# A change to a kernel

A Trainium2 kernel in raw Bass. Each change is traced through the code before it is run; then its result is given, and at the end why.

## The inputs

The reference program's inputs, by name, type and shape:

~~~text
x: float32 [16, 100, 512]
ctx_2048: float32 [16, 361, 512]
mask_1xSxS2_ff0: float32 [1, 100, 361]
L0_attn_w_q: float32 [512, 512]
L0_attn_w_k: float32 [512, 512]
L0_attn_w_v: float32 [512, 512]
L0_attn_w_o: float32 [512, 512]
L0_xattn_Wq: float32 [512, 2048]
L0_xattn_bq: float32 [2048]
L0_xattn_Wk: float32 [512, 512]
L0_xattn_bk: float32 [512]
L0_xattn_Wv: float32 [512, 512]
L0_xattn_bv: float32 [512]
L0_xattn_Wo: float32 [2048, 512]
L0_xattn_qn_w: float32 [128]
L0_xattn_kn_w: float32 [128]
L0_ffn_router_w: float32 [512, 8]
L0_ffn_router_b: float32 [8]
L0_ffn_expert_w: float32 [8, 512, 512]
L0_ffn_expert_b: float32 [8, 512]
L0_ffn_proj_w: float32 [512, 512]
L0_ffn_proj_b: float32 [512]
L0_ffn_norm_w: float32 [512]
~~~

## The kernel

This version passes the check below. Parts that the changes do not touch are left out, as marked.

~~~python
from contextlib import ExitStack
import concourse.bass as bass
from concourse import mybir
F32 = mybir.dt.float32
F32R = mybir.dt.float32r
U32 = mybir.dt.uint32
I32 = mybir.dt.int32
ALU = mybir.AluOpType
ACT = mybir.ActivationFunctionType
AX = mybir.AxisListType
P = 128
B, S, D = 16, 100, 512
DC = D // P
BIG = 3.0e38
LN_EPS = 1e-5
RMS_EPS = 1e-6
SH, SHD = 16, 32
SR = P // SHD
XH, XKV, XHD = 16, 4, 128
XG = XH // XKV
SE = 361
KC, KT = 3, 121
SEP = KC * KT
SEQ = SE + 1
# ... lines 25 to 30 stand in the diff
def wait(eng, sem, value):
    if not isinstance(value, int) or value > 0:
        eng.wait_ge(sem, value)
def product3(eng, out, lhi, llo, rhi, rlo, terms, first=True, last=True):
    mm = None
    n = 3 * len(terms)
    k = 0
    for c in terms:
        for l, r in ((lhi, rhi), (lhi, rlo), (llo, rhi)):
            mm = eng.matmul(out, lhsT=l(c), rhs=r(c), start=first and k == 0, stop=last and k == n - 1)
            k += 1
    return mm
def self_attention_phase(nc, sem, x_nat, xT, w_q, w_k, w_v, w_o, Wq, bq, qn_w, kn_w, causal, ident, x1_d, q_d):
    with ExitStack() as ctx:
        def sb(name, shape, dt=F32):
            return ctx.enter_context(nc.sbuf_tensor(name, shape, dt))
# ... lines 47 to 49 left out
        rms_eps_s = sb("a_rms_eps", [P, XG])
        ln_eps_s = sb("a_ln_eps", [P, 1])
# ... lines 52 to 56 left out
        stage = sb("a_stage", [P, 2, DC, D])
# ... lines 58 to 61 left out
        xTr = sb("a_xTr", [P, DC, 2 * S])
# ... lines 63 to 73 left out
        stat = sb("a_stat", [S, 6])
        mv = sb("a_mv", [S, 2])
        rstd = sb("a_rstd", [S, 1])
# ... lines 77 to 82 left out
        bank = [ctx.enter_context(nc.psum_tensor(f"a_bank{k}", [P, 512], F32)) for k in range(8)]
        s_bank = bank[0:SR]
        consts, w_raw, w_hi, w_lo = sem("a_consts"), [sem("a_w_raw0"), sem("a_w_raw1")], sem("a_w_hi"), sem("a_w_lo")
# ... lines 86 to 95 left out
        ysum, stat_set, mv_set, rstd_set, x1_rdy = sem("ysum"), sem("stat_set"), sem("mv_set"), sem("rstd_set"), sem("x1_rdy")
# ... lines 97 to 100 left out
        pieces = [(w_v, wvh[:], wvl[:]), (w_o, woh[:], wol[:])]
        pieces += [(Wq[n], Wqh[:, n], Wql[:, n]) for n in range(4)]
# ... lines 103 to 115 left out
        def _(sp):
            sp.dma_start(xTr[:], xT[0]).then_inc(xT_in, 16)
            sp.dma_start(causal_s[:], causal).then_inc(causal_in, 16)
            for dst, src, loaded in ((wk_s, w_k, wk_in), (wq_s, w_q, wq_in)):
                for m in range(DC):
                    sp.dma_start(dst[:, :, m * P:(m + 1) * P], src[:, :, m * P:(m + 1) * P]).then_inc(loaded[m], 16)
# ... lines 122 to 124 left out
            sp.dma_start(stage[:, 0], pieces[0][0]).then_inc(w_raw[0], 16)
            sp.dma_start(xs[:], x_nat[0]).then_inc(x_in, 16)
            sp.dma_start(stage[:, 1], pieces[1][0]).then_inc(w_raw[1], 16)
            sp.dma_start(bq_s[:], bq.partition_broadcast(S)).then_inc(bq_in, 16)
            def body(i, par, pair):
                is_int = isinstance(i, int)
                back, front = not (is_int and i == 0), not (is_int and i == B)
                if par == 0 and has_next(pair):
# ... lines 133 to 135 left out
                    sp.dma_start(xTr[:], xT[bass.ds(pair + 1, 1)].rearrange("a p c t -> p (a c) t")).then_inc(xT_in, 16)
                if not back:
                    for n in range(2, len(pieces)):
                        sp.wait_ge(w_lo, n - 1)
                        sp.dma_start(stage[:, n % 2], pieces[n][0]).then_inc(w_raw[n % 2], 16)
# ... lines 141 to 151 left out
            sp.wait_ge(x1_out, 16 * B)
            for slot in q_out:
                sp.wait_ge(slot, 16 * 2 * B)
        @block.tensor
        def _(pe):
# ... lines 157 to 185 left out
            def body(i, par, pair):
# ... lines 187 to 199 left out
                if front:
                    pe.wait_ge(xT_lo, pair + 1)
                    if is_int and i == 0:
                        pe.wait_ge(w_lo, 1)
# ... lines 204 to 256 left out
        def _(act):
# ... lines 258 to 260 left out
            def scaled_q(pair, half):
                act.wait_ge(qs_done, 2 * pair + half + 1)
                act.activation(qTs[:, 2 * half:2 * half + 2].rearrange("p c t -> p (c t)"), bank[half][:, 0:4 * S], ACT.Copy,
                               scale=float(SHD) ** -0.5).then_inc(qs_ev, 1)
# ... lines 265 to 267 left out
            def queries_hi(i, n):
                act.wait_ge(qT_done, 4 * (i - 1) + n + 1)
                wait(act, q_out[n % 2], 16 * (2 * (i - 1) + n // 2))
                act.activation(qo[:, n % 2, 0, :], bank[4 + n % 2][:, 0:XG * S], ACT.Copy,
                               scale=qkw_s[:, 3:4]).then_inc(qT_hi, 1)
# ... lines 273 to 277 left out
            def body(i, par, pair):
# ... lines 279 to 284 left out
                if front:
                    for r in range(SR):
                        act.wait_ge(t_rdy, 4 * i + r + 1)
                        for c in range(DC):
                            h = r * DC + c
                            e = act.activation(probs[:, r, c, :], probs[:, r, c, :], ACT.Exp, scale=-1.0,
                                               bias=nmax[:, h:h + 1], accum_out=psums[:, r, c:c + 1])
# ... lines 292 to 321 left out
        def _(dve):
            def split_lo(n):
                dve.wait_ge(w_hi, n + 1)
                dve.tensor_tensor(pieces[n][2], stage[:, n % 2], pieces[n][1].bitcast(F32),
                                  ALU.subtract).then_inc(w_lo, 1)
# ... lines 327 to 476 left out
def cross_attention_phase(nc, sem, ctxT, Wk, Wv, Wo, bk, bv, mask, ident, x1_d, q_d, x2_d):
    with ExitStack() as ctx:
        def sb(name, shape, dt=F32):
            return ctx.enter_context(nc.sbuf_tensor(name, shape, dt))
# ... lines 481 to 485 left out
        rms_eps_s = sb("b_rms_eps", [P, XG])
        ln_eps_s = sb("b_ln_eps", [P, 1])
        carry = sb("b_carry", [S, XG + 1])
        pcarry = sb("b_pcarry", [P, 16])
        stage = sb("b_stage", [P, 2, 2, D])
# ... lines 491 to 506 left out
        stat, mv, rstd = sb("b_stat", [S, 6]), sb("b_mv", [S, 2]), sb("b_rstd", [S, 1])
# ... lines 508 to 510 left out
        w_raw, w_hi, w_lo = [sem("b_w_raw0"), sem("b_w_raw1")], sem("b_w_hi"), sem("b_w_lo")
# ... lines 512 to 519 left out
        y_done, ysum, stat_set, mv_set = sem("b_y_done"), sem("b_ysum"), sem("b_stat_set"), sem("b_mv_set")
        rstd_set, x2_rdy, x1_in, x2_out = sem("b_rstd_set"), sem("x2_rdy"), sem("x1_in"), sem("x2_out")
        pieces = []
# ... lines 523 to 543 left out
        def _(sp):
            def load_ctx(jn, c):
# ... lines 546 to 549 left out
                src = ctxT[bass.ds(KC * jn + c, 1)].rearrange("a p c t -> p (a c) t")
                sp.dma_start(ctxr[:, c % 2], src).then_inc(ctx_in[c % 2], 16)
            def load_q(n, slot, free):
                wait(sp, s_done, free)
                src = q_d[bass.ds(n, 1)].rearrange("a p h t -> p (a h) t")
# ... lines 555 to 571 left out
            def body(j, par):
                first, last, past = kinds(j)
# ... lines 574 to 604 left out
        def _(pe):
# ... lines 606 to 658 left out
            def output(j, kv, heads=range(XG)):
# ... lines 660 to 663 left out
                mm = product3(pe, y_bank[0:S, :], lambda h: oTh[:, kv, h * S:(h + 1) * S],
                              lambda h: oTl[:, kv, h * S:(h + 1) * S], lambda h: Woh[:, XG * kv + h, :],
                              lambda h: Wol[:, XG * kv + h, :], heads, first=kv == 0 and heads[0] == 0,
                              last=kv == XKV - 1 and heads[-1] == XG - 1)
# ... lines 668 to 678 left out
            def body(j, par):
                first, last, past = kinds(j)
# ... lines 681 to 724 left out
        def _(act):
# ... lines 726 to 750 left out
            def body(j, par):
                first, last, past = kinds(j)
                for s in range(1 if past else 4):
# ... lines 754 to 764 left out
                    if before:
                        kv = (s + 3) % 4
                        act.wait_ge(o_done, n)
                        act.activation(oTh[:, kv, :], o_bank[:, 0:XG * S], ACT.Identity,
                                       bias=bv_s[:, kv:kv + 1]).then_inc(o_hi, 1)
# ... lines 770 to 778 left out
        def _(dve):
            def split_lo(n):
                dve.wait_ge(w_hi, n + 1)
                dve.tensor_tensor(pieces[n][2], stage[:, n % 2], pieces[n][1].bitcast(F32),
                                  ALU.subtract).then_inc(w_lo, 1)
            def key_squares(jn, c):
# ... lines 785 to 787 left out
                dve.tensor_tensor(kn[:, c % 2, :], key_bank(jn, c)[0:KT, :], bk_s[:], ALU.add).then_inc(k_ev, 1)
# ... lines 789 to 796 left out
            def key_norm(jn, c):
                dve.wait_ge(k_rs, 2 * (3 * jn + c + 1))
                k4 = kn[:, c % 2, :].rearrange("t (k d) -> t k d", k=XKV)
                dve.tensor_tensor(k4, k4, krs[:, c, :].unsqueeze(2).to_broadcast([KT, XKV, XHD]),
                                  ALU.mult).then_inc(k_rdy, 1)
            def keys_lo(jn, c, par):
                dve.wait_ge(kt_hi, 3 * jn + c + 1)
                cols = slice(c * KT, (c + 1) * KT)
                dve.tensor_tensor(kTl[:, par, :, cols],
                                  kv_bank[KEY_T_BANK[c]][:, 0:XKV * KT].rearrange("d (k t) -> d k t", k=XKV),
                                  kTh[:, par, :, cols].bitcast(F32), ALU.subtract).then_inc(kt_lo, 1)
            def values_lo(j, c):
                dve.wait_ge(v_hi, 3 * j + c + 1)
                dve.tensor_tensor(Vl[:, c, :], value_bank(j, c)[0:KT, :], Vh[:, c, :].bitcast(F32),
                                  ALU.subtract).then_inc(v_lo, 1)
            def probs_lo(n, c):
                dve.wait_ge(pt_hi, 3 * n + c + 1)
                dve.tensor_tensor(pTl[:, c, :], t_bank[c % 2][0:KT, 0:XG * S], pTh[:, c, :].bitcast(F32),
                                  ALU.subtract).then_inc(pt_lo, 1)
            def masked(j, s, h):
                dve.wait_ge(s_done, 16 * j + 4 * s + h + 1)
                dve.memset(carry[:, h:h + 1], 0.0)
                dve.tensor_tensor_reduce(out=probs[:, s % 2, h, 0:SE], in0=s_bank[h % 2][0:S, 0:SE], in1=mask_s[:],
                                         scale=-1.0, scalar=BIG, op0=ALU.add, op1=ALU.min,
# ... lines 821 to 825 left out
            dve.memset(rms_eps_s[:], XHD * RMS_EPS).then_inc(set_up, 1)
            dve.memset(ln_eps_s[:], LN_EPS).then_inc(set_up, 1)
# ... lines 828 to 845 left out
            def body(j, par):
                first, last, past = kinds(j)
                for s in range(1 if past else 4):
# ... lines 849 to 877 left out
                    if before:
                        kv = (s + 3) % 4
                        dve.wait_ge(o_hi, n)
                        dve.scalar_tensor_tensor(out=oTl[:, kv, :], in0=o_bank[:, 0:XG * S], scalar=bv_s[:, kv:kv + 1],
                                                 in1=oTh[:, kv, :].bitcast(F32), op0=ALU.add,
                                                 op1=ALU.subtract).then_inc(o_lo, 1)
# ... lines 884 to 894 left out
            def residual_norm(j):
                dve.wait_ge(x1_in, 16 * (j + 1))
                dve.wait_ge(y_done, j + 1)
                dve.tensor_tensor(y_s[:], y_bank[0:S, :], x1_s[:], ALU.add).then_inc(ysum, 1)
                dve.wait_ge(ysum, j + 1)
                dve.bn_stats(stat[:], y_s[:]).then_inc(stat_set, 1)
                dve.wait_ge(stat_set, j + 1)
                dve.memset(carry[:, XG:XG + 1], 0.0)
                dve.bn_aggr(mv[:], stat[:]).then_inc(mv_set, 1)
            def apply_norm(j):
                dve.wait_ge(rstd_set, 2 * (j + 1))
                dve.tensor_scalar(y_s[:], y_s[:], mv[:, 0:1], rstd[:, 0:1], ALU.subtract,
                                  ALU.mult).then_inc(x2_rdy, 1)
            over_batches(dve, body)
        @block.gpsimd
        def _(pool):
            def carry_wait(k):
                pool.tensor_tensor(pcarry[:, k:k + 1], half_s[:, 0:1], half_s[:, 0:1], ALU.add)
            def split_ctx(jn, c):
# ... lines 914 to 916 left out
                pool.tensor_scalar(ctxh[:, c], ctxr[:, c % 2], 1.0, 1.0, ALU.mult, ALU.mult).then_inc(ctx_hi, 1)
                pool.wait_ge(ctx_hi, 3 * jn + c + 1)
                pool.tensor_tensor(ctxl[:, c], ctxr[:, c % 2], ctxh[:, c].bitcast(F32),
                                   ALU.subtract).then_inc(ctx_lo, 1)
            def key_rsqrt(jn, c):
                k = 3 * jn + c
                pool.wait_ge(k_ss, k + 1)
                pool.tensor_tensor(krs[:, c, :], kss[:, c, :], rms_eps_s[0:KT, :], ALU.add).then_inc(k_rs, 1)
                pool.wait_ge(k_rs, 2 * k + 1)
                pool.tensor_tensor(krs[:, c, :], krs[:, c, :], half_s[0:KT, :], ALU.pow).then_inc(k_rs, 1)
            def normalise(j, s):
                n = 4 * j + s
                for h in range(XG):
# ... lines 930 to 933 left out
                    pool.tensor_scalar(p, p, rinv[:, s % 2, h:h + 1], 1.0, ALU.mult, ALU.mult).then_inc(p_rdy, 1)
# ... lines 935 to 939 left out
            def body(j, par):
                first, last, past = kinds(j)
                if not past:
                    normalise(j, 0)
                    if not last:
# ... lines 945 to 947 left out
                    if not last:
# ... lines 949 to 951 left out
                    if not last:
                        key_rsqrt(j + 1, 1)
                if not first:
                    pool.wait_ge(mv_set, j)
                    pool.tensor_tensor(rstd[:], mv[:, 1:2], ln_eps_s[0:S, :], ALU.add).then_inc(rstd_set, 1)
                    pool.wait_ge(rstd_set, 2 * j - 1)
                    pool.tensor_tensor(rstd[:], rstd[:], half_s[0:S, 0:1], ALU.pow).then_inc(rstd_set, 1)
                if not past:
                    if not last:
                        key_rsqrt(j + 1, 2)
                    normalise(j, 3)
            over_batches(pool, body)
def feed_forward_phase(nc, sem, x2_d, y_d, router_w, router_b, expert_w, expert_b, proj_w, proj_b, norm_w, route_c, ident, out):
    x2_f = x2_d.rearrange("b s d -> (b s) d")
    out_f = out.rearrange("b s d -> (b s) d")
    with ExitStack() as ctx:
        def sb(name, shape, dt=F32):
            return ctx.enter_context(nc.sbuf_tensor(name, shape, dt))
# ... lines 970 to 992 stand in the diff
        logit, dlogit, elogit, rank = [sb(f"c_{k}", [P, NT, E]) for k in ("logit", "dlogit", "elogit", "rank")]
        picked, counted, first, second = [sb(f"c_{k}", [P, NT, E]) for k in ("picked", "counted", "first", "second")]
        weight, place = sb("c_weight", [P, NT, E]), sb("c_place", [P, NT, E])
        lmax, wsum, winv = sb("c_lmax", [P, NT]), sb("c_wsum", [P, NT]), sb("c_winv", [P, NT])
# ... lines 997 to 1049 stand in the diff
            return flat[4 * k * P:4 * (k + 1) * P, :].rearrange("(t p) d -> p t d", p=P)
        def held(tile, k):
            return tile[0:rows(12), 12] if k == 3 else tile[:, 4 * k:4 * k + 4]
        block = ctx.enter_context(nc.Block())
        @block.sync
        def _(sp):
            sp.dma_start(x2t[:, 0:4], four_tiles(x2_f, 0)).then_inc(x2_in[0], 16)
            sp.dma_start(ident_s[:], ident).then_inc(ident_in, 16)
            sp.dma_start(rw_s[:], router_w).then_inc(rw_in, 16)
            for k in range(1, 4):
                sp.dma_start(held(x2t, k), four_tiles(x2_f, k)).then_inc(x2_in[k], 16)
# ... lines 1061 to 1083 stand in the diff
            sp.wait_ge(out_in, 16 * NT)
        @block.tensor
        def _(pe):
            def transpose_x2(t):
                if t % 4 == 0:
                    pe.wait_ge(x2_in[t // 4], 16)
                wait(pe, xt_ev, t - 1)
                n = rows(t)
                for c in range(DC):
                    mm = pe.transpose(t_bank[t % 2][:, c * P:c * P + n], x2t[0:n, t, c * P:(c + 1) * P], ident_s[0:n, 0:n])
                mm.then_inc(xt_done, 1)
            def logits(t):
                pe.wait_ge(xt_ev, t + 1)
                n = rows(t)
                for c in range(DC):
                    mm = pe.matmul(l_bank[0:n, t * E:(t + 1) * E], lhsT=xTr[:, t % 2, c, 0:n], rhs=rw_s[:, c, :],
# ... lines 1100 to 1112 left out
            pe.matmul(in_bank[:, 0:NT * E], lhsT=below_s, rhs=flat, start=True, stop=True)
            pe.matmul(all_bank[:, 0:NT * E], lhsT=ones_s[:], rhs=flat, start=True, stop=True).then_inc(cnt_done, 1)
            for k in range(2 * NT):
                t = k // 2
                pe.wait_ge(q_rdy, k + 1)
                n = rows(t)
                pe.matmul(tok_bank[:, 0:NJ], lhsT=Qs[0:n, k % 4, :], rhs=Zs[0:n, k % 4, :], start=k == 0,
                          stop=k == 2 * NT - 1).then_inc(tok_done, 1)
            def transpose_slots(j):
                pe.wait_ge(xg_in[j % 3], 16 * (j // 3 + 1))
# ... lines 1123 to 1142 stand in the diff
                    mm = pe.matmul(h_bank[j % 2][:], lhsT=xgh[:, j % 2, c, :], rhs=w[1], start=False, stop=c == DC - 1)
                mm.then_inc(h_done, 1)
            def transpose_combined(t):
                pe.wait_ge(c_rdy, t + 1)
                n = rows(t)
                for c in range(DC):
# ... lines 1149 to 1155 stand in the diff
                    transpose_combined(t + 1)
                pe.wait_ge(c_lo, t + 1)
# ... lines 1158 to 1173 stand in the diff
                wait(act, lg_done, t - 1)
                act.activation(xTr[:, t % 2, :, 0:n], t_bank[t % 2][:].rearrange("p (c t) -> p c t", c=DC)[:, :, 0:n],
                               ACT.Copy).then_inc(xt_ev, 1)
            for n in range(5):
                split_hi(n)
            act.wait_ge(route, 4)
            act.activation(elogit[:], dlogit[:], ACT.Exp).then_inc(exp_rdy, 1)
            for n in range(5, NP):
                split_hi(n)
            def slots_hi(j):
# ... lines 1184 to 1190 stand in the diff
                    slots_hi(j + 1)
# ... lines 1192 to 1201 stand in the diff
                act.activation(r_s[0:n, 0, t], r_s[0:n, 0, t], ACT.Copy, scale=w12[0:n, 0, t:t + 1]).then_inc(r_w1, 1)
            def combined_hi(t):
                n = rows(t)
                act.wait_ge(ct_done, t + 1)
                wait(act, p_done, t - 1)
                act.activation(cTh[:, t % 2, :, 0:n], t_bank[t % 2][:].rearrange("p (c t) -> p c t", c=DC)[:, :, 0:n],
                               ACT.Copy).then_inc(c_hi, 1)
            def square(t):
# ... lines 1210 to 1229 stand in the diff
                return a.unsqueeze(2).to_broadcast([P, NT, E])
            dve.memset(half_s, -0.5).then_inc(set_up, 1)
            dve.memset(rms_eps_s, D * RMS_EPS).then_inc(set_up, 1)
            dve.memset(ln_eps_s, LN_EPS).then_inc(set_up, 1)
            dve.memset(ones_s[:], 1.0).then_inc(set_up, 1)
            for k in range(2):
                dve.memset(run[k][:], 0.0).then_inc(set_up, 1)
                dve.memset(tend[k][:], 0.0).then_inc(set_up, 1)
            dve.memset(logit[:, NT - 1], 0.0).then_inc(set_up, 1)
# ... lines 1239 to 1241 left out
            n = rows(NT - 1)
            dve.tensor_tensor(logit[:, 0:NT - 1], l_bank[:, 0:(NT - 1) * E].rearrange("p (t e) -> p t e", e=E),
                              rb_s[:].unsqueeze(1).to_broadcast([P, NT - 1, E]), ALU.add).then_inc(route, 1)
            dve.tensor_tensor(logit[0:n, NT - 1], l_bank[0:n, (NT - 1) * E:NT * E], rb_s[0:n, :], ALU.add).then_inc(route, 1)
# ... lines 1246 to 1248 left out
            dve.tensor_tensor(dlogit[:], logit[:], over_experts(lmax[:]), ALU.subtract).then_inc(route, 1)
            mine = logit[:].unsqueeze(3).to_broadcast([P, NT, E, E])
            other = logit[:].unsqueeze(2).to_broadcast([P, NT, E, E])
# ... lines 1252 to 1254 left out
            dve.tensor_tensor(equal[:], equal[:], tri_s.rearrange("p (a b) -> p a b", a=E).unsqueeze(1).to_broadcast([P, NT, E, E]),
                              ALU.mult).then_inc(route, 1)
            dve.wait_ge(route, 7)
            dve.tensor_tensor(above[:], above[:], equal[:], ALU.add).then_inc(route, 1)
            dve.wait_ge(route, 8)
            dve.tensor_reduce(rank[:], above[:], AX.X, ALU.add).then_inc(route, 1)
# ... lines 1261 to 1264 left out
            dve.tensor_tensor(second[:], picked[:], first[:], ALU.subtract).then_inc(route, 1)
            dve.tensor_tensor(counted[:], picked[:], over_experts(valid_s), ALU.mult).then_inc(route, 1)
            dve.wait_ge(exp_rdy, 1)
            dve.tensor_tensor(weight[:], picked[:], elogit[:], ALU.mult).then_inc(route, 1)
            dve.wait_ge(route, 14)
            dve.tensor_reduce(wsum[:], weight[:], AX.X, ALU.add).then_inc(route, 1)
# ... lines 1271 to 1273 left out
            dve.tensor_tensor(weight[:], weight[:], over_experts(winv[:]), ALU.mult).then_inc(route, 1)
            dve.wait_ge(cnt_done, 1)
            dve.tensor_copy(run[0][:, 8:8 + NT], all_bank[:, 0:NT * E].rearrange("p (t e) -> p t e", e=E)).then_inc(route, 1)
            for k in range(4):
                old, new, d = run[k % 2], run[1 - k % 2], 1 << k
                dve.wait_ge(route, 18 + k)
                dve.tensor_tensor(new[:, 8:8 + NT], old[:, 8:8 + NT], old[:, 8 - d:8 - d + NT], ALU.add).then_inc(route, 1)
            dve.wait_ge(route, 22)
            count = run[0][:, 8 + NT - 1]
            dve.tensor_tensor(place[:], run[0][:, 7:7 + NT], in_bank[:, 0:NT * E].rearrange("p (t e) -> p t e", e=E),
                              ALU.add).then_inc(route, 1)
            ntile = cmp_s[:].rearrange("p a b -> p (a b)")[:, 0:E * NT].rearrange("p (e k) -> p e k", e=E)
            dve.tensor_tensor(ntile, count.unsqueeze(2).to_broadcast([P, E, NT]), thr_s.unsqueeze(1).to_broadcast([P, E, NT]),
                              ALU.is_gt).then_inc(route, 1)
            dve.wait_ge(route, 24)
            dve.tensor_reduce(tend[0][:, 4:4 + E], ntile, AX.X, ALU.add).then_inc(route, 1)
            for k in range(3):
                old, new, d = tend[k % 2], tend[1 - k % 2], 1 << k
                dve.wait_ge(route, 25 + k)
                dve.tensor_tensor(new[:, 4:4 + E], old[:, 4:4 + E], old[:, 4 - d:4 - d + E], ALU.add).then_inc(route, 1)
            dve.wait_ge(route, 28)
            tbase = tend[1][:, 3:3 + E].unsqueeze(1).to_broadcast([P, NT, E])
            for k, chosen in enumerate((first, second)):
                dve.tensor_tensor(elogit[:], chosen[:], place[:], ALU.mult).then_inc(route, 1)
                dve.tensor_tensor(dlogit[:], chosen[:], tbase, ALU.mult).then_inc(route, 1)
                dve.tensor_tensor(logit[:], chosen[:], weight[:], ALU.mult).then_inc(route, 1)
                dve.wait_ge(route, 31 + 6 * k)
                dve.tensor_reduce(q12[:, k], elogit[:], AX.X, ALU.add).then_inc(route, 1)
                dve.tensor_reduce(tb12[:, k], dlogit[:], AX.X, ALU.add).then_inc(route, 1)
                dve.tensor_reduce(w12[:, k], logit[:], AX.X, ALU.add).then_inc(route, 1)
# ... lines 1304 to 1306 left out
            dve.tensor_tensor(cmp_s[:], flat(q12[:]).unsqueeze(2).to_broadcast([P, 2 * NT, NT - 1]),
                              thr_s[:, 1:NT].unsqueeze(1).to_broadcast([P, 2 * NT, NT - 1]), ALU.is_ge).then_inc(route, 1)
            dve.wait_ge(route, 41)
            dve.tensor_reduce(flat(fl12[:]), cmp_s[:], AX.X, ALU.add).then_inc(route, 1)
            dve.wait_ge(route, 42)
            dve.scalar_tensor_tensor(out=flat(p12[:]), in0=flat(fl12[:]), scalar=-float(P), in1=flat(q12[:]), op0=ALU.mult,
                                     op1=ALU.add).then_inc(route, 1)
            dve.tensor_tensor(flat(t12[:]), flat(fl12[:]), flat(tb12[:]), ALU.add).then_inc(route, 1)
            dve.wait_ge(route, 44)
            for k in range(2 * NT):
                t, pick = k // 2, k % 2
                wait(dve, tok_done, k - 3)
                dve.tensor_scalar(Zs[:, k % 4], slot_s, t12[:, pick, t:t + 1], tokid_s[:, t:t + 1], ALU.is_equal, ALU.mult)
                dve.tensor_scalar(Qs[:, k % 4], iota_s, p12[:, pick, t:t + 1], None, ALU.is_equal).then_inc(q_rdy, 1)
            dve.scalar_tensor_tensor(out=flat(slot12[:]), in0=flat(t12[:]), scalar=float(P), in1=flat(p12[:]), op0=ALU.mult,
                                     op1=ALU.add).then_inc(route, 1)
            dve.tensor_tensor(te_cmp[:], slot_s[0:1, :].unsqueeze(2).to_broadcast([1, NJ, E]),
                              tend[1][0:1, 4:4 + E].unsqueeze(1).to_broadcast([1, NJ, E]), ALU.is_ge).then_inc(route, 1)
            dve.wait_ge(route, 46)
            dve.tensor_reduce(te_f[:], te_cmp[:], AX.X, ALU.add).then_inc(route, 1)
            dve.wait_ge(route, 47)
# ... lines 1328 to 1341 stand in the diff
                dve.wait_ge(h_done, j + 1)
                wait(dve, y_rdy, j - 1)
                dve.tensor_tensor(h_s[:, j % 2], h_bank[j % 2][:], eb_s[:, bass.ds(e, 1), :].rearrange("p a d -> p (a d)"),
                                  ALU.add).then_inc(h_rdy, 1)
            def combine(t):
                n = rows(t)
                dve.wait_ge(r_w1, t + 1)
                dve.scalar_tensor_tensor(out=r_s[0:n, 0, t], in0=r_s[0:n, 1, t], scalar=w12[0:n, 1, t:t + 1], in1=r_s[0:n, 0, t],
                                         op0=ALU.mult, op1=ALU.add).then_inc(c_rdy, 1)
            def combined_lo(t):
                n = rows(t)
                dve.wait_ge(c_hi, t + 1)
                dve.tensor_tensor(cTl[:, t % 2, :, 0:n], t_bank[t % 2][:].rearrange("p (c t) -> p c t", c=DC)[:, :, 0:n],
                                  cTh[:, t % 2, :, 0:n].bitcast(F32), ALU.subtract).then_inc(c_lo, 1)
# ... lines 1356 to 1436 stand in the diff
            for slot in y_out:
# ... lines 1438 to 1450 stand in the diff
    y_d = nc.dram_tensor("y_d", (NJ * P, D), F32, kind="Internal").ap()
    q_d = nc.dram_tensor("q_d", (B * XKV, P, 2, XG * S), F32, kind="Internal").ap()
    first = []
    def early_sem(name):
        first.append(nc.alloc_semaphore(name=name))
        return first[-1]
    with ExitStack() as ctx:
        def sem(name):
            return ctx.enter_context(nc.semaphore(name))
# ... lines 1460 to 1468 left out
        feed_forward_phase(nc, sem, x2_d, y_d, a["router_w"], a["router_b"], a["expert_w"], a["expert_b"],
                           a["proj_w"], a["proj_b"], a["norm_w"], a["route_c"], a["ident"], out)
def layouts(inputs):
    import numpy as np
    def chunks(w):
        return w.reshape(w.shape[0] // P, P, w.shape[1]).transpose(1, 0, 2)
    a = {k: np.asarray(v) for k, v in inputs.items()}
    x, context = a["x"], a["ctx_2048"]
    padded = np.zeros((B, SEP, D), context.dtype)
    padded[:, :SE] = context
    token = np.arange(NT)[None, :] * P + np.arange(P)[:, None]
    route_c = np.concatenate([
        np.triu(np.ones((P, P)), 1),
# ... lines 1482 to 1488 stand in the diff
    arrays = {
        "x": x,
        "xT": x.reshape(B // 2, 2, S, DC, P).transpose(0, 4, 3, 1, 2).reshape(B // 2, P, DC, 2 * S),
        "w_q": chunks(a["L0_attn_w_q"].T),
        "w_k": chunks(a["L0_attn_w_k"].T),
        "w_v": chunks(a["L0_attn_w_v"].T),
        "w_o": chunks(a["L0_attn_w_o"].T),
        "Wq": a["L0_xattn_Wq"].reshape(DC, P, XKV, XG * XHD).transpose(2, 1, 0, 3),
# ... lines 1497 to 1499 left out
        "causal": np.triu(np.full((S, S), -BIG, np.float32), 1),
        "ident": np.eye(P, dtype=np.float32),
        "ctxT": padded.reshape(B, KC, KT, DC, P).transpose(0, 1, 4, 3, 2).reshape(B * KC, P, DC, KT),
# ... lines 1503 to 1510 left out
        "expert_w": a["L0_ffn_expert_w"].reshape(E, DC, P, D).transpose(0, 2, 1, 3),
        "expert_b": a["L0_ffn_expert_b"],
        "proj_w": chunks(a["L0_ffn_proj_w"]),
        "proj_b": a["L0_ffn_proj_b"],
        "norm_w": a["L0_ffn_norm_w"],
        "route_c": route_c,
    }
    return {k: np.ascontiguousarray(v) for k, v in arrays.items()}
def kernel(**inputs):
# ... lines 1520 to 1524 left out
    out = nc.dram_tensor("out", (B, S, D), F32, kind="ExternalOutput").ap()
# ... lines 1526 to 1528 left out
~~~

## The check

Each version is built for the chip and then run in the instruction-level simulator with its race detector on. The run must end, and the outputs must be finite and agree with the reference within bounds. A version can fail by a data race, a semaphore race, a deadlock, NaN or inf, wrong values, a read of memory that it has not written, or a refusal by the build. The simulator fills memory that was never written with NaN and refuses most reads of bytes that still belong to an earlier tile.

## Change 1, to the kernel above

~~~diff
--- before.py
+++ after.py
@@ -25,6 +25,7 @@
 E = 8
 NT = 13
 NJ = 32
+X2T_PIECE = 12
 ROUTE_WIDTHS = (P, P, NJ, E * E, NT, NT, NT)
 ROUTE_COLS = sum(ROUTE_WIDTHS)
 ROUTE_SPANS = [(sum(ROUTE_WIDTHS[:k]), sum(ROUTE_WIDTHS[:k + 1])) for k in range(len(ROUTE_WIDTHS))]
@@ -970,23 +971,18 @@
         ident_s = sb("c_ident", [P, P])
         cst = sb("c_cst", [P, ROUTE_COLS])
         below_s, iota_s, slot_s, tri_s, thr_s, tokid_s, valid_s = [cst[:, a:b] for a, b in ROUTE_SPANS]
-        small = sb("c_small", [P, 9 * NT + 4])
+        small = sb("c_small", [P, 8 * NT + 4])
         half_s, rms_eps_s, ln_eps_s = small[:, 0:1], small[:, 1:2], small[:, 2:3]
         ss, rr, rstd = [[small[:, 4 + k * NT + t:5 + k * NT + t] for t in range(NT)] for k in range(3)]
         mv = [small[:, 4 + 3 * NT + 2 * t:6 + 3 * NT + 2 * t] for t in range(NT)]
         w12 = small[:, 4 + 5 * NT:4 + 7 * NT].rearrange("p (k t) -> p k t", k=2)
-        shift = [small[:, 4 + 7 * NT + t:5 + 7 * NT + t] for t in range(NT)]
+        stat = sb("c_stat", [P, NT, 6])
         rb_s = sb("c_rb", [P, E])
         rw_s = sb("c_rw", [P, DC, E])
         ones_s = sb("c_ones", [P, P])
-        x2a = sb("c_x2a", [P, 3, D])
-        with nc.sbuf_tensor("c_xTr", [P, 2, DC, P], F32) as xTr:
-            pass
-        pb_s, pbl = sb("c_pb", [1, D]), sb("c_pbl", [1, D], F32R)
+        xTr = sb("c_xTr", [P, 2, DC, P])
         xg = sb("c_xg", [P, 3, D])
-        with nc.sbuf_tensor("c_Q", [P, 4, P], F32) as Qs, nc.sbuf_tensor("c_Z", [P, 4, NJ], F32) as Zs:
-            pass
-        nw_s, ones_r = sb("c_nw", [P, D]), sb("c_ones_r", [1, P], F32R)
+        Qs, Zs = sb("c_Q", [P, 4, P]), sb("c_Z", [P, 4, NJ])
         tok_s = sb("c_tok", [P, NJ], U32)
         slot12 = sb("c_slot12", [P, 2, NT], U32)
         te_s = sb("c_te", [1, NJ], I32)
@@ -997,53 +993,56 @@
         run = [sb(f"c_run{k}", [P, 8 + NT, E]) for k in range(2)]
         tend = [sb(f"c_tend{k}", [P, 4 + E]) for k in range(2)]
         q12, tb12, fl12, p12, t12 = [sb(f"c_{k}", [P, 2, NT]) for k in ("q12", "tb12", "fl12", "p12", "t12")]
-        with nc.sbuf_tensor("c_cmp", [P, 2 * NT, NT - 1], F32) as cmp_s, \
-                nc.sbuf_tensor("c_te_cmp", [1, NJ, E], F32) as te_cmp:
-            pass
-        pbh, stat, te_f = sb("c_pbh", [1, D], F32R), sb("c_stat", [P, NT, 6]), sb("c_te_f", [1, NJ])
+        cmp_s = sb("c_cmp", [P, 2 * NT, NT - 1])
+        te_cmp, te_f = sb("c_te_cmp", [1, NJ, E]), sb("c_te_f", [1, NJ])
         with nc.sbuf_tensor("c_above", [P, NT, E, E], F32) as above, nc.sbuf_tensor("c_equal", [P, NT, E, E], F32) as equal:
             pass
         eb_s = sb("c_eb", [P, E, D])
-        with nc.sbuf_tensor("c_stage", [P, 4, 2 * D], F32) as stage:
-            pass
         xgh, xgl = sb("c_xgh", [P, 2, DC, P], F32R), sb("c_xgl", [P, 2, DC, P], F32R)
         h_s, y_s = sb("c_h", [P, 2, D]), sb("c_y", [P, 2, D])
+        with nc.sbuf_tensor("c_Pskip", [P, DC, D], F32), nc.sbuf_tensor("c_Praw", [P, DC, D], F32) as Praw:
+            pass
         Phl = sb("c_Phl", [P, 2, DC, D], F32R)
         with ExitStack() as tail:
             def tl(name, shape, dt=F32):
                 return tail.enter_context(nc.sbuf_tensor(name, shape, dt))
+            pb_s, nw_s = tl("c_pb", [P, D]), tl("c_nw", [P, D])
             r_s = tl("c_r", [P, 2, NT, D])
-            x2b = tl("c_x2b", [P, NT - 3, D])
+            x2r = tl("c_x2r", [P, NT, D])
             u_s = tl("c_u", [P, NT, D])
             junk = tl("c_junk", [P, 2, D])
             cTh, cTl = tl("c_cTh", [P, 2, DC, P], F32R), tl("c_cTl", [P, 2, DC, P], F32R)
         with nc.sbuf_tensor("c_Elow", [P, 6, 2, DC, D], F32R), nc.sbuf_tensor("c_x2t", [P, NT, D], F32) as x2t:
             pass
+        with ExitStack() as raw:
+            Eraw = []
+            for e in range(E):
+                raw.enter_context(nc.sbuf_tensor(f"c_Eskip{e}", [P, DC, D], F32))
+                Eraw.append(raw.enter_context(nc.sbuf_tensor(f"c_Eraw{e}", [P, DC, D], F32)))
         Ehl = sb("c_Ehl", [P, E, 2, DC, D], F32R)
         bank = [ctx.enter_context(nc.psum_tensor(f"c_bank{k}", [P, 512], F32)) for k in range(8)]
         t_bank, h_bank, p_bank = bank[0:2], bank[2:4], bank[2:4]
         l_bank, in_bank, all_bank, tok_bank = bank[4:8]
         x2_in, consts, rw_in, eb_in = [sem(f"c_x2_in{k}") for k in range(4)], sem("c_consts"), sem("c_rw_in"), sem("c_eb_in")
         ident_in, set_up = sem("c_ident_in"), sem("c_set_up")
-        w_raw, w_hi, w_lo = [sem(f"c_w_raw{k}") for k in range(4)], sem("c_w_hi"), sem("c_w_lo")
+        w_raw, w_hi, w_lo = [sem(f"c_w_raw{k}") for k in range(4)], sem("c_w_hi"), [sem("c_w_lo_pool"), sem("c_w_lo_dve")]
         xt_done, xt_ev, lg_done, route, exp_rdy = sem("c_xt_done"), sem("c_xt_ev"), sem("c_lg_done"), sem("c_route"), sem("c_exp_rdy")
         cnt_done, q_rdy, tok_done, tok_set = sem("c_cnt_done"), sem("c_q_rdy"), sem("c_tok_done"), sem("c_tok_set")
         xg_in, gt_done, g_hi, g_lo = [sem(f"c_xg_in{k}") for k in range(3)], sem("c_gt_done"), sem("c_g_hi"), sem("c_g_lo")
         h_done, h_rdy, y_rdy, y_out = sem("c_h_done"), sem("c_h_rdy"), sem("c_y_rdy"), [sem("c_y_out0"), sem("c_y_out1")]
         r_in, r_w1, c_rdy = [sem(f"c_r_in{k}") for k in range(4)], sem("c_r_w1"), sem("c_c_rdy")
         ct_done, c_hi, c_lo, p_done = sem("c_ct_done"), sem("c_c_hi"), sem("c_c_lo"), sem("c_p_done")
-        tail_in, pb_split = sem("c_tail_in"), sem("c_pb_split")
-        ms_set, var_set, shift_set = sem("c_ms_set"), sem("c_var_set"), sem("c_shift_set")
+        x2r_in, tail_in, nw_set, x2p_set = sem("c_x2r_in"), sem("c_tail_in"), sem("c_nw_set"), sem("c_x2p_set")
         u_rdy, sq_done, rr_set, norm_step = sem("c_u_rdy"), sem("c_sq_done"), sem("c_rr_set"), sem("c_norm_step")
         mv_set, rstd_set, o_rdy, out_in = sem("c_mv_set"), sem("c_rstd_set"), sem("c_o_rdy"), sem("c_out_in")
-        pieces = [(expert_w[e, :, 2 * k:2 * k + 2], Ehl[:, e, 0, 2 * k:2 * k + 2], Ehl[:, e, 1, 2 * k:2 * k + 2])
-                  for e in range(E) for k in range(2)]
-        pieces += [(proj_w[:, 2 * k:2 * k + 2], Phl[:, 0, 2 * k:2 * k + 2], Phl[:, 1, 2 * k:2 * k + 2]) for k in range(2)]
+        def piece(src, raw, hl, k):
+            half = slice(2 * k, 2 * k + 2)
+            return [src[:, half]] + [a[:, half].rearrange("p c d -> p (c d)") for a in (raw, hl[:, 0], hl[:, 1])]
+        pieces = [piece(expert_w[e], Eraw[e], Ehl[:, e], k) for e in range(E) for k in range(2)]
+        pieces += [piece(proj_w, Praw, Phl, k) for k in range(2)]
         NP = len(pieces)
         def rows(t):
             return P if t < NT - 1 else B * S - P * (NT - 1)
-        def x2_tile(t):
-            return x2a[0:rows(t), t] if t < 3 else x2b[0:rows(t), t - 3]
         def four_tiles(flat, k):
             if k == 3:
                 return flat[12 * P:B * S, :]
@@ -1061,23 +1060,23 @@
             sp.dma_start(cst[:], route_c).then_inc(consts, 16)
             sp.dma_start(rb_s[:], router_b.partition_broadcast(P)).then_inc(consts, 16)
             for n in range(NP):
-                if n >= 4:
-                    sp.wait_ge(w_lo, n - 3)
-                sp.dma_start(stage[:, n % 4].rearrange("p (c d) -> p c d", c=2), pieces[n][0]).then_inc(w_raw[n % 4], 16)
+                if n == X2T_PIECE:
+                    sp.wait_ge(xt_done, NT)
+                raw = pieces[n][1].rearrange("p (c d) -> p c d", c=2)
+                sp.dma_start(raw, pieces[n][0]).then_inc(w_raw[n % 4], 16)
                 if n == 11:
                     sp.wait_ge(route, 9)
                     sp.dma_start(eb_s[:], expert_b.partition_broadcast(P)).then_inc(eb_in, 16)
             for j in range(NJ):
                 sp.wait_ge(y_rdy, j + 1)
                 sp.dma_start(y_d[j * P:(j + 1) * P, :], y_s[:, j % 2]).then_inc(y_out[j % 2], 16)
-                if j == 0:
-                    sp.dma_start(pb_s[:], proj_b.rearrange("(a d) -> a d", a=1)).then_inc(tail_in, 16)
-                    sp.dma_start(nw_s[:], norm_w.partition_broadcast(P)).then_inc(tail_in, 16)
-                    sp.dma_start(x2a[:], x2_f[0:3 * P, :].rearrange("(t p) d -> p t d", p=P)).then_inc(x2_in[0], 16)
-            sp.wait_ge(h_done, NJ)
-            for k in range(3):
-                sp.dma_start(x2b[:, 3 * k:3 * k + 3], x2_f[(3 + 3 * k) * P:(6 + 3 * k) * P, :].rearrange("(t p) d -> p t d", p=P)).then_inc(x2_in[k + 1], 16)
-            sp.dma_start(x2b[0:rows(NT - 1), NT - 4], x2_f[(NT - 1) * P:B * S, :]).then_inc(x2_in[0], 16)
+                if j == NJ - 1:
+                    sp.wait_ge(h_done, NJ)
+                    for k in range(4):
+                        sp.dma_start(held(x2r, k), four_tiles(x2_f, k)).then_inc(x2r_in, 16)
+                        if k == 0:
+                            sp.dma_start(pb_s[:], proj_b.partition_broadcast(P)).then_inc(tail_in, 16)
+                            sp.dma_start(nw_s[:], norm_w.partition_broadcast(P)).then_inc(tail_in, 16)
             for t in range(NT):
                 sp.wait_ge(o_rdy, t + 1)
                 sp.dma_start(out_f[t * P:t * P + rows(t), :], u_s[0:rows(t), t]).then_inc(out_in, 16)
@@ -1123,20 +1122,17 @@
                 for c in range(DC):
                     mm = pe.transpose(t_bank[j % 2][:, c * P:(c + 1) * P], xg[:, j % 3, c * P:(c + 1) * P], ident_s[:])
                 mm.then_inc(gt_done, 1)
-            def expert(j):
-                return pe.value_load(te_s[0:1, j:j + 1], min_val=0, max_val=E - 1)
             transpose_slots(0)
-            e_next = expert(0)
-            pe.wait_ge(w_lo, NP)
             for j in range(NJ):
-                e = e_next
                 if j + 1 < NJ:
                     transpose_slots(j + 1)
                 pe.wait_ge(g_lo, j + 1)
                 wait(pe, h_rdy, j - 1)
+                if j < E:
+                    pe.wait_ge(w_lo[0], j + 1)
+                    pe.wait_ge(w_lo[1], j + 1)
+                e = pe.value_load(te_s[0:1, j:j + 1], min_val=0, max_val=E - 1)
                 for c in range(DC):
-                    if c == DC - 1 and j + 1 < NJ:
-                        e_next = expert(j + 1)
                     w = [Ehl[:, bass.ds(e, 1), k, c, :].rearrange("p a d -> p (a d)") for k in range(2)]
                     pe.matmul(h_bank[j % 2][:], lhsT=xgh[:, j % 2, c, :], rhs=w[0], start=c == 0, stop=False)
                     pe.matmul(h_bank[j % 2][:], lhsT=xgl[:, j % 2, c, :], rhs=w[0], start=False, stop=False)
@@ -1149,7 +1145,7 @@
                     mm = pe.transpose(t_bank[t % 2][:, c * P:c * P + n], r_s[0:n, 0, t, c * P:(c + 1) * P], ident_s[0:n, 0:n])
                 mm.then_inc(ct_done, 1)
             pe.wait_ge(h_rdy, NJ)
-            pe.wait_ge(pb_split, 3)
+            pe.wait_ge(w_lo[0], E + 2)
             transpose_combined(0)
             for t in range(NT):
                 if t + 1 < NT:
@@ -1158,16 +1154,14 @@
                 wait(pe, u_rdy, t - 1)
                 n = rows(t)
                 product3(pe, p_bank[t % 2][0:n, :], lambda c: cTh[:, t % 2, c, 0:n], lambda c: cTl[:, t % 2, c, 0:n],
-                         lambda c: Phl[:, 0, c, :], lambda c: Phl[:, 1, c, :], range(DC), last=False)
-                pe.matmul(p_bank[t % 2][0:n, :], lhsT=ones_r[:, 0:n], rhs=pbh[:], start=False, stop=False)
-                pe.matmul(p_bank[t % 2][0:n, :], lhsT=ones_r[:, 0:n], rhs=pbl[:], start=False, stop=True).then_inc(p_done, 1)
+                         lambda c: Phl[:, 0, c, :], lambda c: Phl[:, 1, c, :], range(DC)).then_inc(p_done, 1)
         @block.scalar
         def _(act):
             def split_hi(n):
                 act.wait_ge(w_raw[n % 4], 16 * (n // 4 + 1))
-                if n == 12:
+                if n == X2T_PIECE:
                     act.wait_ge(xt_done, NT)
-                act.activation(pieces[n][1].rearrange("p c d -> p (c d)"), stage[:, n % 4], ACT.Copy).then_inc(w_hi, 1)
+                act.activation(pieces[n][2], pieces[n][1], ACT.Copy).then_inc(w_hi, 1)
             for t in range(NT):
                 n = rows(t)
                 act.wait_ge(xt_done, t + 1)
@@ -1184,7 +1178,6 @@
                 act.wait_ge(gt_done, j + 1)
                 wait(act, h_done, j - 1)
                 act.activation(xgh[:, j % 2].rearrange("p c t -> p (c t)"), t_bank[j % 2][:], ACT.Copy).then_inc(g_hi, 1)
-            act.wait_ge(w_lo, NP)
             slots_hi(0)
             for j in range(NJ):
                 if j + 1 < NJ:
@@ -1192,10 +1185,6 @@
                 act.wait_ge(h_rdy, j + 1)
                 wait(act, y_out[j % 2], 16 * (j // 2))
                 act.activation(y_s[:, j % 2], h_s[:, j % 2], ACT.Silu).then_inc(y_rdy, 1)
-                if j == 1:
-                    act.wait_ge(tail_in, 32)
-                    act.activation(ones_r[:], ones_s[0:1, :], ACT.Copy).then_inc(pb_split, 1)
-                    act.activation(pbh[:], pb_s[:], ACT.Copy).then_inc(pb_split, 1)
             def weigh_first(t):
                 n = rows(t)
                 act.wait_ge(r_in[t % 4], 32 * (t // 4 + 1))
@@ -1210,20 +1199,14 @@
                 n = rows(t)
                 act.wait_ge(u_rdy, t + 1)
                 act.activation(junk[0:n, t % 2], u_s[0:n, t], ACT.Square, accum_out=ss[t][0:n, :]).then_inc(sq_done, 1)
-            def layer_norm(t):
-                n = rows(t)
-                act.wait_ge(shift_set, t + 1)
-                act.activation(u_s[0:n, t], u_s[0:n, t], ACT.Identity, scale=rstd[t][0:n, :], bias=shift[t][0:n, :]).then_inc(o_rdy, 1)
             weigh_first(0)
-            for t in range(NT + 3):
+            for t in range(NT + 1):
                 if t + 1 < NT:
                     weigh_first(t + 1)
                 if t < NT:
                     combined_hi(t)
-                if 1 <= t <= NT:
+                if t:
                     square(t - 1)
-                if t >= 3:
-                    layer_norm(t - 3)
         @block.vector
         def _(dve):
             def over_experts(a):
@@ -1328,14 +1311,20 @@
             dve.tensor_scalar(te_s[:], te_f[:], float(E - 1), None, ALU.min).then_inc(route, 1)
             dve.wait_ge(tok_done, 2 * NT)
             dve.tensor_copy(tok_s[:], tok_bank[:, 0:NJ]).then_inc(tok_set, 1)
+            def split_lo(n):
+                dve.wait_ge(w_hi, n + 1)
+                dve.tensor_tensor(pieces[n][3], pieces[n][1], pieces[n][2].bitcast(F32), ALU.subtract).then_inc(w_lo[1], 1)
             def slots_lo(j):
                 dve.wait_ge(g_hi, j + 1)
                 dve.tensor_tensor(xgl[:, j % 2].rearrange("p c t -> p (c t)"), t_bank[j % 2][:],
                                   xgh[:, j % 2].bitcast(F32).rearrange("p c t -> p (c t)"), ALU.subtract).then_inc(g_lo, 1)
             dve.wait_ge(eb_in, 16)
             dve.wait_ge(route, 48)
+            split_lo(1)
             slots_lo(0)
             for j in range(NJ):
+                if j + 1 < E:
+                    split_lo(2 * j + 3)
                 if j + 1 < NJ:
                     slots_lo(j + 1)
                 e = dve.value_load(te_s[0:1, j:j + 1], min_val=0, max_val=E - 1)
@@ -1356,81 +1345,80 @@
             def residual(t):
                 n = rows(t)
                 dve.wait_ge(p_done, t + 1)
-                if t == NT - 1:
-                    dve.wait_ge(x2_in[0], 48)
-                elif t % 3 == 0:
-                    dve.wait_ge(x2_in[t // 3], 32)
-                dve.tensor_tensor(u_s[0:n, t], p_bank[t % 2][0:n, :], x2_tile(t), ALU.add).then_inc(u_rdy, 1)
-            def mean_square(t):
-                n = rows(t)
-                dve.wait_ge(sq_done, t + 1)
-                dve.tensor_scalar(rr[t][0:n, :], ss[t][0:n, :], D * RMS_EPS, None, ALU.add).then_inc(ms_set, 1)
+                dve.wait_ge(x2p_set, t + 1)
+                dve.tensor_tensor(u_s[0:n, t], p_bank[t % 2][0:n, :], u_s[0:n, t], ALU.add).then_inc(u_rdy, 1)
             def rms_norm(t):
                 n = rows(t)
                 u = u_s[0:n, t]
-                dve.wait_ge(rr_set, t + 1)
+                dve.wait_ge(rr_set, 2 * (t + 1))
                 dve.scalar_tensor_tensor(out=u, in0=u, scalar=rr[t][0:n, :], in1=nw_s[0:n, :], op0=ALU.mult,
                                          op1=ALU.mult).then_inc(norm_step, 1)
                 dve.wait_ge(norm_step, 3 * t + 1)
-                dve.tensor_tensor(u, u, x2_tile(t), ALU.add).then_inc(norm_step, 1)
+                dve.tensor_tensor(u, u, x2r[0:n, t], ALU.add).then_inc(norm_step, 1)
                 dve.wait_ge(norm_step, 3 * t + 2)
                 dve.bn_stats(stat[0:n, t], u).then_inc(norm_step, 1)
                 dve.wait_ge(norm_step, 3 * t + 3)
                 dve.bn_aggr(mv[t][0:n, :], stat[0:n, t]).then_inc(mv_set, 1)
-                dve.wait_ge(mv_set, t + 1)
-                dve.tensor_scalar(rstd[t][0:n, :], mv[t][0:n, 1:2], LN_EPS, None, ALU.add).then_inc(var_set, 1)
-            def mean_shift(t):
-                n = rows(t)
-                dve.wait_ge(rstd_set, t + 1)
-                dve.scalar_tensor_tensor(out=shift[t][0:n, :], in0=mv[t][0:n, 0:1], scalar=-1.0, in1=rstd[t][0:n, :], op0=ALU.mult,
-                                         op1=ALU.mult).then_inc(shift_set, 1)
+            def layer_norm(t):
+                n = rows(t)
+                dve.wait_ge(rstd_set, 2 * (t + 1))
+                dve.tensor_scalar(u_s[0:n, t], u_s[0:n, t], mv[t][0:n, 0:1], rstd[t][0:n, :], ALU.subtract,
+                                  ALU.mult).then_inc(o_rdy, 1)
             dve.wait_ge(tail_in, 32)
-            dve.wait_ge(pb_split, 2)
-            dve.tensor_tensor(pbl[:], pb_s[:], pbh[:].bitcast(F32), ALU.subtract).then_inc(pb_split, 1)
-            dve.tensor_scalar(nw_s[:], nw_s[:], float(D) ** 0.5, None, ALU.mult).then_inc(pb_split, 1)
-            dve.wait_ge(pb_split, 4)
+            dve.tensor_scalar(nw_s[:], nw_s[:], float(D) ** 0.5, None, ALU.mult).then_inc(nw_set, 1)
+            dve.wait_ge(nw_set, 1)
             combine(0)
             for t in range(NT + 3):
                 if t + 1 < NT:
                     combine(t + 1)
                 if t < NT:
                     combined_lo(t)
-                if 2 <= t <= NT + 1:
-                    mean_square(t - 2)
                 if 1 <= t <= NT:
                     residual(t - 1)
-                if t >= 3:
-                    mean_shift(t - 3)
                 if 2 <= t <= NT + 1:
                     rms_norm(t - 2)
+                if t >= 3:
+                    layer_norm(t - 3)
         @block.gpsimd
         def _(pool):
             def split_lo(n):
                 pool.wait_ge(w_hi, n + 1)
-                pool.tensor_tensor(pieces[n][2].rearrange("p c d -> p (c d)"), stage[:, n % 4],
-                                   pieces[n][1].bitcast(F32).rearrange("p c d -> p (c d)"), ALU.subtract).then_inc(w_lo, 1)
+                pool.tensor_tensor(pieces[n][3], pieces[n][1], pieces[n][2].bitcast(F32), ALU.subtract).then_inc(w_lo[0], 1)
             def gather_slots(j):
                 wait(pool, gt_done, j - 2)
                 pool.indirect_dma_start(out=xg[:, j % 3], out_offset=None, in_=x2_f,
                                         in_offset=bass.IndirectOffsetOnAxis(ap=tok_s[:, j:j + 1], axis=0)).then_inc(xg_in[j % 3], 16)
-            for n in range(NP):
-                split_lo(n)
+            pool.wait_ge(route, 44)
+            for e in range(2):
+                split_lo(2 * e)
             pool.wait_ge(tok_set, 1)
             for j in range(NJ):
                 gather_slots(j)
+                if 2 <= j + 2 < E:
+                    split_lo(2 * (j + 2))
+                if j in (E, E + 1):
+                    split_lo(2 * E + j - E)
             def gather_results(t):
                 n = rows(t)
                 wait(pool, r_w1, t - 3)
                 for k in range(2):
                     pool.indirect_dma_start(out=r_s[0:n, k, t], out_offset=None, in_=y_d,
                                             in_offset=bass.IndirectOffsetOnAxis(ap=slot12[0:n, k, t:t + 1], axis=0)).then_inc(r_in[t % 4], 16)
+            def biased_residual(t):
+                n = rows(t)
+                pool.wait_ge(x2r_in, 16 * 4)
+                pool.tensor_tensor(u_s[0:n, t], x2r[0:n, t], pb_s[0:n, :], ALU.add).then_inc(x2p_set, 1)
             def rms(t):
                 n = rows(t)
-                pool.wait_ge(ms_set, t + 1)
+                pool.wait_ge(sq_done, t + 1)
+                pool.tensor_tensor(rr[t][0:n, :], ss[t][0:n, :], rms_eps_s[0:n, :], ALU.add).then_inc(rr_set, 1)
+                pool.wait_ge(rr_set, 2 * t + 1)
                 pool.tensor_tensor(rr[t][0:n, :], rr[t][0:n, :], half_s[0:n, :], ALU.pow).then_inc(rr_set, 1)
             def ln(t):
                 n = rows(t)
-                pool.wait_ge(var_set, t + 1)
+                pool.wait_ge(mv_set, t + 1)
+                pool.tensor_tensor(rstd[t][0:n, :], mv[t][0:n, 1:2], ln_eps_s[0:n, :], ALU.add).then_inc(rstd_set, 1)
+                pool.wait_ge(rstd_set, 2 * t + 1)
                 pool.tensor_tensor(rstd[t][0:n, :], rstd[t][0:n, :], half_s[0:n, :], ALU.pow).then_inc(rstd_set, 1)
             pool.wait_ge(h_done, NJ)
             pool.wait_ge(set_up, 3)
@@ -1438,13 +1426,18 @@
                 pool.wait_ge(slot, 16 * NJ // 2)
             for t in range(3):
                 gather_results(t)
+            pool.wait_ge(tail_in, 32)
+            biased_residual(0)
+            biased_residual(1)
             for t in range(NT + 2):
                 if t + 3 < NT:
                     gather_results(t + 3)
-                if 2 <= t:
-                    ln(t - 2)
+                if t + 2 < NT:
+                    biased_residual(t + 2)
                 if 1 <= t <= NT:
                     rms(t - 1)
+                if t >= 2:
+                    ln(t - 2)
 def build(nc, args, out):
     x1_d = nc.dram_tensor("x1_d", (B, S, D), F32, kind="Internal").ap()
     x2_d = nc.dram_tensor("x2_d", (B, S, D), F32, kind="Internal").ap()
@@ -1482,7 +1475,7 @@
         np.broadcast_to(np.arange(P), (P, P)),
         np.broadcast_to(np.arange(NJ), (P, NJ)),
         np.broadcast_to(np.tril(np.ones((E, E)), -1).reshape(1, E * E), (P, E * E)),
-        np.broadcast_to(np.arange(NT) * P, (P, NT)),
+        np.broadcast_to(np.where(np.arange(NT) > 0, np.arange(NT) * P, -1), (P, NT)),
         token,
         token < B * S,
     ], 1).astype(np.float32)
~~~

### Trace

1. Hunks in order.
- Constant `X2T_PIECE = 12`.
- SBUF layout: `small` shrinks to 8*NT+4. `stat`, `xTr`, `Qs`, `Zs`, `cmp_s` and `te_cmp` get their own space. `stage` and the split x2 tiles go. `Praw`/`Phl` and `Eraw`/`Ehl` become overlays. `pb_s`, `nw_s` and `x2r` join the tail.
- Semaphores: `w_lo` becomes a Pool/DVE pair. `x2r_in`, `nw_set` and `x2p_set` are new. `w_raw` stays at four.
- SP: the weight load loop loses its `w_lo` wait, and the tail loads move.
- PE: per-tile `w_lo` waits, `value_load` after them, no bias matmuls.
- ACT: `split_hi` reads raw in place. The bias split and `layer_norm` go.
- DVE: splits the odd pieces and takes `layer_norm`.
- Pool: splits the even pieces, adds the bias, and does two-step rms and ln.
- Host: the first threshold becomes -1.

2. Overlays. `Eskip{e}` and `Eraw{e}` are 8192 bytes each, so raw e sits at e*16384+8192, which is exactly `Ehl[:, e, 1]`. The low part is written over raw, element on element, from `pieces[n][1]` to `pieces[n][3]`. ACT has finished reading raw by then, because both splitters do `wait_ge(w_hi, n + 1)`. `Praw` lies on `Phl[:, 1]` the same way. These match.

3. Does a raw load hit `x2t`? `c_Elow` is 6*16384 = 98304 bytes and `x2t` spans 98304..124928, which is experts 6 and 7. Piece 12 is the first half of expert 6. SP does `sp.wait_ge(xt_done, NT)` at n == 12, and all 13 transposes increment `xt_done`. ACT waits for the same. Closed.

4. Space, bytes per partition. From `ident_s` to `ones_s`: 512+1564+432+312+32+128+512 = 3492. `xTr` 4096, `xg` 6144, `Qs` 2048 and `Zs` 512 give 16292. tok, slot12 and te add 360, giving 16652. The ten [NT,E] tiles add 4160 and the three [NT] tiles 156, giving 20968. run 1344, tend 96, the five q-like tiles 520, cmp 1248, te_cmp 1024 and te_f 128 give 25328. eb 16384, xgh/xgl 8192, h/y 8192, Phl 16384 and Ehl 131072 give 205552. The Trainium skill's SBUF page puts the usable size near 208 KiB, leaving about 7,000. The tail set (4096+53248+26624+26624+4096+8192 = 122880) fits inside Ehl's range.

5. Is tile j's expert always split in time? With thr[0] = -1, `count is_gt` is true at least once, so each expert owns at least one tile and tile j has expert at most j. The number of tiles stays within 25+7 = 32 = NJ, an empty expert included: k empty experts give at most 25+(7-k)+k. The later comparison uses `thr_s[:, 1:NT]`, which is unchanged.
Pool splits 0 and 2 before its loop, then 4..14 at j = 0..5, then 16 and 17 at j = 8 and 9. `w_lo[0]` ends at 10 = E+2. DVE splits 1, then 3..15 at j = 0..6, ending at 8. PE's waits for j+1 on both mean experts 0..j are complete. `te_s` is complete before `g_lo` 1, since DVE passes `route` 48 first.

6. Could the queues block? SP needs `route` 9 at n = 11 and `xt_done` 13 at n = 12, and neither needs later pieces. ACT's 18 splits need only raw loads, `route` 4 and `xt_done`. Pool at trip j needs `gt_done` j-2 and then `w_hi`. PE at tile j needs piece 2j, which Pool makes after gather j-2. No cycle appears.

7. Now the removed block: `if n >= 4: sp.wait_ge(w_lo, n - 3)`. It protected the stage slots, which no longer exist. It also kept piece n from being issued before piece n-4 had been received and consumed. What now separates two loads on one semaphore?
The issue is `sp.dma_start(raw, pieces[n][0]).then_inc(w_raw[n % 4], 16)`, and the wait is `act.wait_ge(w_raw[n % 4], 16 * (n // 4 + 1))`. Run by hand:
- n = 0: 16 onto w_raw[0]. n = 1, 2, 3: the other three.
- n = 4: 16 onto w_raw[0], with no wait between. n = 8: another 16 onto w_raw[0]. SP's first stops are `route` 9 after piece 11 and `xt_done` at 12, so pieces 0, 4 and 8 may all be in flight.
- ACT at n = 0 waits for w_raw[0] >= 16. Piece 4's 16 can meet it, or a mix of piece 0's and piece 4's engine increments.
- ACT at n = 4 waits for 32, which pieces 0 and 8 could supply.
- w_raw[1..3] show the same pattern with pieces 1/5/9, 2/6/10 and 3/7/11.

8. Does the shared SP queue close that? The Trainium skill's DMA page says completion is not FIFO per issuing engine. It also says that when two in-flight DMAs share a semaphore, a threshold for the earlier one can pass before its data has landed. `route` 9 does not depend on pieces 0..11 having landed, and it comes after their issue anyway. ACT's wait is the only receipt of these loads before raw is read. Nothing closes the question. ACT's read of raw 0 is then also unordered with its DMA write, a consequence of the ambiguous wait.

9. Other DMA semaphores for contrast. `r_in[t % 4]` is reused only after `r_w1` t-3. `xg_in[j % 3]` follows `gt_done`, and `y_out[j % 2]` follows ACT's wait. `x2r_in` (64) and `tail_in` (32) are waited for as full totals. Only `w_raw` has intermediate thresholds over loads in flight.

10. Tail. SP's `h_done` NJ comes before the `pb_s`, `nw_s` and `x2r` loads. Pool waits for `h_done` NJ and `x2r_in` 64 before writing `u_s`. DVE's `residual` waits for `x2p_set` t+1 and `p_done` t+1. `rr_set` and `rstd_set` step by 2 per tile, and their waits (2t+1, 2t+2) agree. `p_bank` reuse follows `h_rdy` NJ and `u_rdy` t-1. No fault here.

11. Weighing. Values, space, overlays and progress hold on the printed lines. The one fault is the wait on `w_raw`: three loads per semaphore with nothing ordering their increments, met at the first `split_hi`. It holds by structure on every schedule, so a race detector should report it even if the simulated loads land in order. The forecast is a semaphore race on `c_w_raw0` or a sibling, with the raw-data race as its shadow.

Verdict before the run: it fails with a semaphore race (chance of passing: 13 in 100).

### Result

The version failed with a semaphore race.

~~~text
SemaphoreRace: Activation (I-9413) waits for semaphore $209 c_w_raw0 >= 16, which can be met by SP (I-6368) (incremented it to 16) and also by SP (I-6376) (incremented it to 48): on hardware the wait may pass after either.
~~~

## Trying a fix

Step 7 found this: both SP increments in the message, to 16 and 48 on `c_w_raw0`, belong to unordered loads sharing `w_raw[0]`. Each load needs ordering after ACT's wait for piece n-4; `w_hi` at n-3 supplies that without extra semaphores or the old low-split wait.

~~~diff
--- before.py
+++ after.py
@@ -1061,4 +1061,6 @@
             sp.dma_start(rb_s[:], router_b.partition_broadcast(P)).then_inc(consts, 16)
             for n in range(NP):
+                if n >= 4:
+                    sp.wait_ge(w_hi, n - 3)
                 if n == X2T_PIECE:
                     sp.wait_ge(xt_done, NT)
~~~

`w_hi` n-3 completes only after ACT's wait for piece n-4, so piece n cannot meet that wait, and each `w_raw` semaphore has one load in flight. The new risk is a cycle: ACT pauses at `route` 4 after five splits, while SP needs six for piece 9. The routing needs no later piece, so it advances. Semaphore and space totals stay unchanged. A fault hidden in the overlays or tail remains the main doubt. Chance of passing: 86 in 100.

The patched version passed the check.

The pass, in the simulator and not on a chip, confirms that the new wait cures the race and closes no cycle. It adds more order than receipt needs: piece n also waits for ACT's activation of piece n-4. A wait by SP on `w_raw[n % 4]` for `16 * (n // 4)` would order less. So the try is too strict in "Each load needs ordering after ACT's wait": ordering the load after the increments which that wait counts is also enough. That routing needs no later piece rested in part on left-out PE and DVE lines.

## Why change 1 failed

The rule, from the DMA page and the message, is that unordered loads in flight on one semaphore can make an intermediate threshold ambiguous. Before the change `sp.wait_ge(w_lo, n - 3)` protected ACT's unchanged wait: piece n stayed back until piece n-4 had landed and been split. In-place buffers made it needless for storage, not for counting.

A chip could be harmed (not run): the page reports stale reads from such sharing. ACT, and later the splitters, could read weights that have not landed.

The trace in hindsight. The forecast was right, by the real cause. Step 7 decided it, and step 8 ruled out the shared queue as an order.

Step 1 is false in giving Pool the even pieces and DVE the odd ones: Pool also splits piece 17, as step 5 has it. Step 11 is false in "three loads per semaphore" if taken over the whole loop. Of 18 pieces, `w_raw[0]` and `w_raw[1]` get five each and the other two four each. The waits on `route` 9 and `xt_done` do not make the earlier raw loads land, so in the failing version pieces 12 to 17 are unordered with them too.

The space sum recounts to 205552, the tail to 122880, and the split counts to 10 and 8. The patched version's pass supports steps 2 to 5, 9 and 10 in the simulator only. For step 6 it shows progress with the new wait added, which is more order than the step weighed. Steps 3, 6 and 8 rested in part on left-out lines: the calls of `transpose_x2` and some of DVE's lines before `route` 9 are not printed.

To carry over. When a change gives each load its own buffer and drops the slot-reuse wait, check whether that wait also ordered DMAs sharing a completion semaphore. An intermediate threshold is safe when each load that it does not count is ordered after the wait, or after the increments that the wait counts. One semaphore per load in flight also does it.
